# A change to a kernel

A Trainium2 kernel in Tile. Each change is traced through the code before it is run; then its result is given, and at the end why.

## The inputs

From the reference program:

~~~python
kernel_name = 'mk_flamingo_gated_d1_seqx_r8_662c69'
~~~

The reference program's inputs, by name, type and shape:

~~~text
x: float32 [16, 128, 256]
ctx_2048: float32 [16, 128, 256]
g_xattn: float32 [1]
g_ffn: float32 [1]
L0_xattn_Wq: float32 [256, 256]
L0_xattn_bq: float32 [256]
L0_xattn_Wkv: float32 [256, 512]
L0_xattn_bkv: float32 [512]
L0_xattn_Wp: float32 [256, 256]
L0_xattn_bp: float32 [256]
L0_ffn_router_w: float32 [32, 256]
L0_ffn_expert_bias: float32 [32]
L0_ffn_gate_w: float32 [32, 128, 256]
L0_ffn_up_w: float32 [32, 128, 256]
L0_ffn_down_w: float32 [32, 256, 128]
L0_ffn_shared_gate_w: float32 [128, 256]
L0_ffn_shared_up_w: float32 [128, 256]
L0_ffn_shared_down_w: float32 [256, 128]
~~~

## The kernel

This version passes the check below. Parts that the changes do not touch are left out, as marked.

~~~python
import math
from collections import deque
from contextlib import ExitStack
import concourse.bass as bass
import concourse.tile as tile
from concourse import mybir
from concourse.bass import ds, ts
from concourse.masks import make_identity, make_upper_triangular
from concourse._compat import with_exitstack
F32 = mybir.dt.float32
BF16 = mybir.dt.bfloat16
F16 = mybir.dt.float16
U8 = mybir.dt.uint8
I8 = mybir.dt.int8
# ... lines 15 to 18 left out
AX = mybir.AxisListType
PSUM = bass.MemoryType.PSUM
DRAM = bass.MemoryType.DRAM
P = 128
T = 2048
D = 256
H = 16
HD = 16
E = 32
TOPK = 4
NQB = T // P
NKB = T // P
# ... lines 31 to 38 left out
NB = 512
GROUPS = [4, 4]
PER = 2
# ... lines 42 to 51 left out
SIZE_A = 1024
PIECES = (("m1", 0), ("m1", 256), ("m0", 256))
CUTS = ((0, (0, 512, 1024)), (2, (0, 512, 1024)))
EXP_CUTS = ((0, 1024), (0, 512, 1024))
N_CUTS = sum(len(c) - 1 for _, c in CUTS)
N_EXP = sum(len(c) - 1 for c in EXP_CUTS)
LAT = 0.2
# ... lines 59 to 66 left out
class Part:
    def __init__(
        self, pe=0.0, act=0.0, dve=0.0, pool=0.0, dma=0.0, wait=0.0, either=False, res=(), after=None, bank=None, busy=None, flow=False
    ):
        self.pe, self.act, self.dve, self.pool, self.dma = pe, act, dve, pool, dma
        self.wait, self.either, self.res, self.after, self.bank = wait, either, res, after, bank
        self.busy, self.flow = pe if busy is None else busy, flow
def on_pe(t, **kw):
    return Part(pe=t, res=("psum",), **kw)
def on_dve(t, **kw):
    return Part(dve=t, **kw)
def on_act(t, **kw):
    return Part(act=t, **kw)
def on_any(n=256, times=1, **kw):
    return Part(act=times * act_time(n), dve=times * dve_time(n), either=True, **kw)
def other(wait=0.0, **kw):
    return Part(wait=wait, **kw)
class Op:
    def __init__(self, key, engine, time, deps, emit, prev):
        self.key, self.engine, self.time, self.deps = key, engine, time, deps
        self.emit, self.prev = emit, prev
class Work:
    ENGINES = ("pe", "act", "dve")
    def __init__(self):
        self.tasks = []
        self.free = {}
        self.now = {e: 0.0 for e in self.ENGINES + ("pool", "dma")}
        self.queues = {e: deque() for e in self.ENGINES}
        self.pending, self.ends = {}, {}
        self.last = {}
        self.banks = {}
        self.budget = {e: 0.0 for e in self.ENGINES}
        self.pe_busy = 0.0
        self.alone = False
        self.engine = "act"
        self.current = None
# ... lines 103 to 126 left out
        self.now[o.engine] = start + o.time
        self.ends[o.key] = o.engine, start + o.time
# ... lines 129 to 131 left out
    def add(self, gen, rank, at=None):
        t = {"gen": gen, "part": None, "rank": rank, "bank": None, "ready": 0.0, "busy": False}
        if at is None:
            at = self.current["ready"] if self.current else max(self.now[e] for e in self.ENGINES)
        t["ready"] = at
        self.tasks.append(t)
        self.tasks.sort(key=lambda t: t["rank"])
        self.fetch(t)
        return t
# ... lines 141 to 152 left out
        if p.after is not None and p.after not in self.ends:
            return False
        return all(self.free.get(r) for r in p.res)
# ... lines 156 to 158 left out
    def begin(self, t):
        p = t["part"]
        at = t["ready"]
        if p.after is not None and p.after in self.ends:
            at = max(at, self.ends[p.after][1] + LAT)
        bank = p.bank or t["bank"]
        if p.pe:
            if "psum" in p.res:
                at = max(at, min(self.bank_free(b[0], "pe") for b in self.free["psum"]))
            elif bank:
                at = max(at, self.bank_free(bank, "pe"))
# ... lines 170 to 180 left out
    def do_part(self, t, start, e, n):
# ... lines 182 to 188 left out
        if p.pool:
            self.now["pool"] = end = max(self.now["pool"], end + LAT * bool(e)) + p.pool
        ready = end
        if p.dma:
            end = self.transfer(end, p.dma)
        bank = p.bank or t["bank"]
        t["ready"] = ready if p.flow else end + LAT
        self.fetch(t)
        bank = bank if e != "pe" or p.bank else t["bank"]
        if bank and e:
            self.banks[bank] = e, start + n
    def transfer(self, at, n):
        self.now["dma"] = max(self.now["dma"], at + 1.4) + n
        return self.now["dma"] + 1.0
# ... lines 203 to 205 left out
    def run(self):
        while self.tasks or self.pending:
            memo = {}
            best = None
            heads = {}
            for e, q in self.queues.items():
                if q:
                    o = q[0]
                    heads[e] = start = self.op_start(o, memo)
                    if not any(d in self.pending for d in o.deps):
                        if best is None or start - 0.05 < best[0]:
                            best = start - 0.05, o, start, None, 0.0, 0.0
            for t in self.tasks:
                if not self.able(t):
                    continue
                start, e, n = self.begin(t)
                late = max(0.0, start + n - heads[e]) if e in heads else 0.0
                if late > 0.05 and late > self.budget[e]:
                    continue
                key = start - 0.2 + 0.03 * t["rank"]
                if best is None or key < best[0]:
                    best = key, t, start, e, n, late
            _, what, start, e, n, late = best
            if isinstance(what, Op):
                self.do_op(what, start)
            else:
                if late > 0.05:
                    self.budget[e] -= late
                self.do_part(what, start, e, n)
    def step(self, t):
        if not self.able(t):
            t = next(
                o for o in self.tasks
# ... lines 239 to 241 left out
    def finish(self, t):
        while t in self.tasks:
            self.step(t)
@with_exitstack
def flamingo_kernel(
    ctx: ExitStack,
    tc: tile.TileContext,
    x: bass.AP,
    ctx_t: bass.AP,
    g_xattn: bass.AP,
    g_ffn: bass.AP,
    wq: bass.AP,
    bq: bass.AP,
    wkv: bass.AP,
    bk: bass.AP,
    bv: bass.AP,
    wp: bass.AP,
    bp: bass.AP,
    router_t: bass.AP,
    expert_bias: bass.AP,
    experts: bass.AP,
    out: bass.AP,
):
    nc = tc.nc
    def pool(name, bufs, **kw):
        return ctx.enter_context(tc.tile_pool(name=name, bufs=bufs, **kw))
# ... lines 268 to 280 stand in the diff
    wordp = pool("wordp", N_WORDS)
    qk = pool("qk", 1)
    small = pool("small", 3)
    xs = pool("xs", 1)
# ... lines 285 to 299 stand in the diff
            free["psum"].append(self.at)
            if self.task:
                self.task["bank"] = None
    def evac(to, src, scale=None):
        if routed.engine == "act":
            if scale is None:
                nc.scalar.copy(to, src)
            else:
                nc.scalar.activation(to, src, AF.Copy, scale=scale)
        elif scale is None:
# ... lines 310 to 317 stand in the diff
    nc.vector.tensor_copy(identr, ident)
    ones3 = const.tile([3, P], BF16, name="ones3")
    nc.vector.memset(ones3, 1.0)
    bias3 = const.tile([3, 3 * D], BF16, name="bias3")
    neghalf = const.tile([P, 2], F32, name="neghalf")
    nc.vector.memset(neghalf, -0.5)
    ones2 = const.tile([P, 2], F16, name="ones2")
# ... lines 325 to 343 stand in the diff
                nc.vector.scalar_tensor_tensor(
                    bias3[:, ts(i, D)] if k == 2 else acc, src_k, one, acc, ALU.mult, ALU.add
                )
    kTs = [big.tile([P, T], F32R, tag="big", name=f"kT{i}") for i in range(H // 2)]
    qTb = [big.tile([P, H, P], F32R, tag="big", name=f"qT{i}") for i in range(N_QT)]
    for qT in qTb:
        nc.gpsimd.memset(qT.bitcast(F32), 0.0)
    v_sb = const.tile([P, NKB, D], F16, name="v_sb")
    v_off = const.tile([2, 4, D], BF16, name="v_off")
    v_step = const.tile([P, 2], F32, name="v_step")
    words = []
    for i in range(N_WORDS):
        w = wordp.tile([P, T], F16, tag="words", name=f"words{i}")
# ... lines 357 to 366 stand in the diff
        amax = small.tile([P, n, 1], F32, tag="amax", name=f"amax_{name}")
        nc.vector.tensor_reduce(amax, src, AX.X, ALU.max, apply_absolute_value=True)
        yield on_dve(0.08)
        step = small.tile([P, n, 1], F32, tag="step", name=f"step_{name}")
        nc.vector.tensor_scalar(step, amax, 1.0 / 127.0, 1e-8, ALU.mult, ALU.max)
        inv = small.tile([P, n, 1], F32, tag="inv", name=f"inv_{name}")
# ... lines 373 to 394 stand in the diff
    gates = const.tile([P, 2], F32, name="gates")
# ... lines 396 to 438 stand in the diff
            to[:, :, :, 0, :],
            hi.rearrange("p n (o d) -> p n o d", o=1).to_broadcast([P, 32, 2, HD]),
# ... lines 441 to 487 stand in the diff
                    ps[0:2, ts(g, P)], ones2, v_sb[:, 4 * g + i, ts(c2, P)],
# ... lines 489 to 499 stand in the diff
    def layernorm(src, to, nb, name):
        st = small.tile([P, nb, 6], F32, tag=f"st{nb}", name=f"st_{name}")
        mv = small.tile([P, nb, 2], F32, tag=f"mv{nb}", name=f"mv_{name}")
        for b in range(nb):
            yield on_dve(0.34)
            nc.vector.bn_stats(st[:, b, :], src[:, b, :])
        yield on_dve(0.1 * nb + 0.1, pool=0.75 + (not routed.alone) * 1.7 * nb)
        for b in range(nb):
# ... lines 508 to 512 left out
        if routed.alone:
            yield on_dve(0.3 * nb)
        for b in range(nb):
            linear().tensor_scalar(
                to[:, b, :], src[:, b, :], mv[:, b, 0:1], rstd[:, b : b + 1],
# ... lines 518 to 521 left out
    def turned(src, to):
        yield on_pe(0.22)
        ps = Piece()
        for c in range(2):
            nc.tensor.transpose(ps[:, ts(c, P)], src[:, ts(c, P)], ident)
        yield on_any()
        evac(to, ps[:, :].rearrange("p (c t) -> p c t", t=P))
        ps.give()
    qTs, tqs, sums, oraw = {}, {}, {}, {}
    def prepare(qb):
        yield other(dma=0.36)
        n = f"q{qb}"
        xq = xs.tile([P, 1, D], F32, tag="xq", name=f"x{n}")
        nc.sync.dma_start(xq, x_p[:, qb : qb + 1, :])
        xn = qk.tile([P, 1, D], F32, tag="xn", name=f"xn{n}")
        yield from layernorm(xq, xn, 1, n)
        xnT = qk.tile([P, 2, P], F32, tag="xnT", name=f"xnT{n}")
        yield from turned(xn[:, 0, :], xnT)
        yield on_pe(1.0)
        ps = Piece()
        nc.tensor.matmul(ps[:, :], ones3, bias3[:, ts(1, D)], start=True, stop=False)
        for c in range(2):
# ... lines 544 to 550 stand in the diff
        yield on_dve(0.2, pool=3.4)
        hi = qk.tile([P, H, HD], F32, tag="hi", name=f"hi_{n}")
        nc.vector.tensor_scalar(
            hi.bitcast(I32), tq.bitcast(I32), HIGH12, None, ALU.bitwise_and
        )
        qp = qk.tile([P, H, 4, HD], F32R, tag="qp", name=f"qp{qb}")
        for i in range(2):
            nc.gpsimd.tensor_copy(qp[:, :, i, :], hi)
            nc.gpsimd.tensor_tensor(qp[:, :, 2 + i, :], tq, hi, ALU.subtract)
        tqs[qb] = qp
    def turn_queries(qb):
        qT = qTb[qb % N_QT]
        q2 = tqs[qb].rearrange("p (j e) i d -> p j (e i d)", e=2)
        for g in range(4):
            yield on_pe(0.12)
            ps = Piece()
            pr = ps[:, :].bitcast(F32R)
            for j in range(2):
                nc.tensor.transpose(pr[:, ts(j, P)], q2[:, 2 * g + j, :], identr)
            yield on_any(256, times=2)
            for e in range(2):
                pp = slice(64 * e, 64 * e + 64)
                evac(qT[pp, 4 * g + e : 4 * g + 4 : 2, :], pr[pp].rearrange("p (j q) -> p j q", q=P))
            ps.give()
        free["qp"].append(0)
        qTs[qb] = qT
    mxs, nTs = {}, {}
    def place(u, c):
        a = SIZE_A
        return (f"a{u % 2}" if c == 0 else "x"), (T - a if c else a), (a if c else 0)
    touched = {}
    def touch(key, ins, a, b):
        before = touched.setdefault(key, deque(maxlen=8))
        for other_ins, a2, b2 in before:
            if (b <= a2 or b2 <= a) and ins.ins.engine != other_ins.ins.engine:
                tc.declare_no_dep(ins.ins, other_ins.ins, reason="another bank of PSUM")
        before.append((ins, a, b))
    def minima(u):
        return mxs[u - u % N_MX][:, u % N_MX, :]
    def scores(u, c, i):
        qb, h = divmod(u, H)
        key, n, k0 = place(u, c)
        e = i * NB
        ins = nc.tensor.matmul(
            psum[key][:, ds(e, NB)], qTs[qb][:, h, :], kTs[h // 2][:, ds(k0 + e, NB)],
            start=True, stop=True,
        )
        touch(key, ins, e, e + NB)
    def minimum(u, c, i):
        key, n, k0 = place(u, c)
        if c == 0 and i == 0 and u % N_MX == 0:
            mxs[u] = small.tile([P, N_MX, 5], F32, tag="mx", name=f"mx{u}", bufs=2)
        first, cuts = CUTS[c]
        a, b = cuts[i : i + 2]
        k = first + i
        ins = nc.vector.tensor_scalar(
            unread[k][:, : b - a], psum[key][:, a:b], LOG255, None,
# ... lines 608 to 610 left out
    def bias(u):
        mx = minima(u)
        nc.vector.tensor_reduce(mx[:, 4:5], mx[:, :N_CUTS], AX.X, ALU.min)
    def exponential(u, c, i):
        qb, h = divmod(u, H)
        key, n, k0 = place(u, c)
        if qb % 2 == 0 and h == 0 and c == 1 and i == 0:
            sums[qb // 2] = small.tile([P, 2, H, N_EXP], F32, tag="sums", name=f"sums{qb}")
# ... lines 619 to 622 left out
        ins = nc.scalar.activation(
            o, psum[key][:, a:b], AF.Exp, bias=minima(u)[:, 4:5], scale=-1.0,
            accum_out=sums[qb // 2][:, qb % 2, h, j : j + 1],
        )
        touch(key, ins, a, b)
    def turn_dma(u):
        nT = nts.tile([P, NKB, P], F16, tag="nT", name=f"nT{u}")
        nc.sync.dma_start_transpose(nT, words[u % N_WORDS])
        nTs[u] = [nT[:, kb, :] for kb in range(NKB)]
    def products(u):
        qb, h = divmod(u, H)
        ps = psum["m0"]
        hs = ts(h, HD)
        o = ps[:, ts(u % 4, HD)]
        nT = nTs.pop(u)
        for g in range(4):
            nc.tensor.matmul(o, negk, v_off[:, g, hs], start=(g == 0), stop=False)
            for kb in range(4 * g, 4 * g + 4):
                nc.tensor.matmul(o, nT[kb], v_sb[:, kb, hs], start=False, stop=(kb == NKB - 1))
    def keep_warm(n):
        for i in range(n):
            nc.tensor.matmul(
                psum["m0"][:, 64:PIECE], warm[:, :P], warm[:, 64:], start=True, stop=True
            )
    def keep_products(u):
        qb, h = divmod(u, H)
        if qb % 2 == 0 and h == 1:
            while qb // 2 - 2 in oraw:
                routed.step(finishing[0])
            oraw[qb // 2] = xs.tile([P, 2, D], F32, tag="oraw", name=f"oraw{qb}", bufs=2)
        evac(
            oraw[qb // 2][:, qb % 2, ds((h - 1) * HD, 2 * HD)],
            psum["m0"][:, ds((u - 1) % 4 * HD, 2 * HD)],
        )
    groups = []
    for g, npair in enumerate(GROUPS):
# ... lines 659 to 661 left out
        groups.append(dict(
# ... lines 663 to 665 left out
            h=dram.tile([nt, D], F32, name=f"h{g}"),
            y=dram.tile([(E + nov) * P, D], F32, name=f"y{g}"),
            u=const.tile([P, 2 * npair, E], F32, name=f"u{g}"),
            acc=const.tile([P, E], BF16, name=f"acc{g}"),
            base=dram.tile([npair, P, 2, D], F32, name=f"base{g}"),
        ))
    def group_of(pr):
        return next(g for g in groups if g["p0"] <= pr < g["p0"] + g["np"])
    upper = const.tile([P, P], BF16, name="upper")
    uppere = const.tile([E, E], BF16, name="uppere")
    onesb = const.tile([P, P], BF16, name="onesb")
    onesh = const.tile([E, P], F16, name="onesh")
    e_cap = const.tile([P, E], F32, name="e_cap")
    ecol = const.tile([E, 1], F32, name="ecol")
    pcol = const.tile([P, 1], F32, name="pcol")
# ... lines 681 to 686 stand in the diff
        nc.vector.tensor_tensor(uf, uf, ident, ALU.add)
        nc.vector.tensor_copy(uppere, uf[0:E, 0:E])
        nc.vector.memset(onesb, 1.0)
        nc.vector.memset(onesh, 1.0)
        nc.vector.memset(ones4, 1.0)
        it = tmp.tile([P, P], I32, tag="it", name="it")
        nc.gpsimd.iota(it, [[1, P]], base=0, channel_multiplier=0)
        nc.vector.tensor_copy(jrow, it)
        nc.vector.tensor_scalar(e_cap, jrow[:, :E], float(CAP), None, ALU.mult)
        ip = tmp.tile([P, 1], I32, tag="ip", name="ip")
        nc.gpsimd.iota(ip, [[0, 1]], base=0, channel_multiplier=1)
        nc.vector.tensor_copy(pcol, ip)
        nc.vector.tensor_copy(ecol, pcol[0:E, :])
        zero = tmp.tile([P, E * CAP * 2 // P // 8], F32, tag="zero", name="zero")
        nc.vector.memset(zero, 0.0)
        for g in groups:
            nc.vector.memset(g["acc"], 0.0)
            for i in range(8):
                n = E * CAP // 8
                nc.sync.dma_start(
                    g["slots"][ds(i * n, n), :].rearrange("(p n) d -> p (n d)", p=P), zero
                )
# ... lines 709 to 714 stand in the diff
        for i in range(N_WTS):
            new_weights([moe.tile([P, 3 * D], F32, name=f"w{i}_{c}") for c in range(PER)])
        for i in range(N_QUAD):
            new_quad(moe.tile([P, 2, PER, D], F32, name=f"quad{i}"))
        free["out"].append(moe.tile([P, 2, D], F32, name="out0"))
    def new_weights(ws):
        free["w"].append(ws)
    def new_quad(two):
        n = next(quad_names)
        free["quad"].append((two, const.tile([P, PER, 2], F32, name=f"tb{n}")))
    quad_names = iter(range(100))
    def new_big():
        two = big.tile([P, PER, 3 * D], F32, tag="big", name=f"wb{len(free['w'])}")
        new_weights([two[:, c] for c in range(PER)])
    def after_attention():
        for i in range(N_NT):
            new_quad(nts.tile([P, 2, PER, D], F32, tag="nT", name=f"quadt{i}"))
        for i in range(N_WORDS):
            free["out"].append(wordp.tile([P, 2, D], F32, tag="words", name=f"outw{i}"))
    sel = const.tile([P, 2, E + 8], F32, name="sel")
    nc.gpsimd.memset(sel[:, :, E:], FAR)
    def finish(pr):
        yield on_dve(0.2, dma=0.01)
        fin = late["fin"]
        g = group_of(pr)
        def f(name):
            return fin.tile([P, 2, D], F32, tag="f", name=f"{name}{pr}")
        xf = xs.tile([P, 2, D], F32, tag="xf", name=f"xf{pr}")
        nc.sync.dma_start(xf, x_p[:, ts(pr, 2), :])
        sm = sums.pop(pr)
        r = small.tile([P, 2 * H, 1], F32, tag="r", name=f"r{pr}")
        s2 = sm.rearrange("p b h c -> p (b h) c")
        nc.vector.tensor_reduce(r, s2, AX.X, ALU.add)
        yield on_dve(0.4, pool=1.1)
# ... lines 749 to 751 left out
        nc.gpsimd.tensor_tensor(
            o.rearrange("p b (h d) -> p (b h) d", d=HD),
            oraw.pop(pr).rearrange("p b (h d) -> p (b h) d", d=HD),
            r.to_broadcast([P, 2 * H, HD]),
# ... lines 756 to 758 left out
        for b in range(2):
            yield from turned(o[:, b, :], oT[:, b])
        for b in range(2):
            yield on_pe(1.0)
            ps = Piece()
            nc.tensor.matmul(ps[:, :], ones3, bias3[:, ts(2, D)], start=True, stop=False)
# ... lines 765 to 768 left out
            yield on_dve(0.35)
            nc.vector.tensor_tensor(xf[:, b, :], ps[:, :], xf[:, b, :], ALU.add)
            ps.give()
        hn = f("hn")
        yield from layernorm(xf, hn, 2, f"h{pr}")
        nc.sync.dma_start(
            g["h"][ds((pr - g["p0"]) * 2 * P, 2 * P), :].rearrange("(b p) d -> p b d", p=P), hn
        )
        hT = f("hT").rearrange("p b (c t) -> p b c t", c=2)
        for b in range(2):
            yield from turned(hn[:, b, :], hT[:, b])
        ps = None
        for b in range(2):
            yield on_pe(0.87, busy=0.1) if b == 0 else Part(pe=0.87, busy=0.1)
            ps = ps or Piece()
            for c in range(2):
                nc.tensor.matmul(
                    ps[:, ts(b, E)], hT[:, b, c, :], wr_sb[:, c, :],
                    start=(c == 0), stop=(c == 1),
                )
        yield from route(pr, g, ps)
        yield from expert(
            [hT[:, b] for b in range(2)], [shared_w] * 2, [f("cl"), f("tm")], shared_sum(pr, xf)
        )
        nc.sync.dma_start(g["base"][pr - g["p0"]], xf)
# ... lines 794 to 815 left out
        yield on_act(0.36, pool=0 if routed.alone else 1.9)
# ... lines 817 to 839 left out
    def route(pr, g, ps):
# ... lines 841 to 850 left out
        nc.scalar.activation(ex, ab, AF.Exp, scale=-1.0)
# ... lines 852 to 871 left out
        for _ in range(3):
# ... lines 873 to 892 left out
        yield on_dve(0.2, pool=0.3)
# ... lines 894 to 901 left out
        yield on_dve(0.25, pool=0.3)
# ... lines 903 to 907 left out
        ps = Piece()
        acc = g["acc"]
# ... lines 910 to 915 left out
        yield on_dve(0.2, pool=1.2)
# ... lines 917 to 973 left out
    def plan(g):
# ... lines 975 to 980 left out
        ps = Piece()
        nc.tensor.matmul(ps[0:E, :P], g["acc"], onesb, start=True, stop=True)
# ... lines 983 to 991 left out
        ps = Piece()
# ... lines 993 to 1018 left out
        ps = Piece()
# ... lines 1020 to 1023 left out
        at = const.tile([1, 2, nov], I32, name=f"at{n}")
# ... lines 1025 to 1046 left out
        yield on_dve(0.8, pool=2.0)
# ... lines 1048 to 1068 left out
    def quad(g, q):
        n = f"{g['i']}_{q}"
        yield other(dma=0.12, res=("quad",))
        token = free["quad"].pop(0)
        two, tb = token
# ... lines 1074 to 1077 left out
        yield other(pool=2.2, dma=0.73)
# ... lines 1079 to 1084 left out
        while q not in g["ws"]:
            yield other(wait=0.5)
        routed.current["ready"] = max(routed.current["ready"], g["ws"][q][1])
        ws, _ = g["ws"].pop(q)
# ... lines 1089 to 1100 left out
    def load_weights():
        for g in groups:
            for q in range((E + g["nov"]) // PER):
                while q * PER >= E and "at" not in g:
                    yield other(wait=1.0)
                yield other(dma=2.2, res=("w",))
                ws = free["w"].pop(0)
                for c in range(PER):
                    t0 = q * PER + c
                    row = t0 * P if t0 < E else at_tile(g, 0, t0 - E)
                    nc.sync.dma_start(ws[c], experts[ds(row, P), :])
                g["ws"][q] = ws, routed.current["ready"]
    def experts_of(g):
        while g["open"]:
            yield other(wait=1)
        nq = (E + g["nov"]) // PER
        live = []
        for q in range(nq):
            while sum(t in routed.tasks for t in live) >= MOST:
                yield other(wait=1)
            live.append(routed.add(quad(g, q), 3))
        routed.add(collect(g, live), 5)
    def collect(g, live):
        while any(t in routed.tasks for t in live):
            yield other(wait=1)
        p0 = 0
        while p0 < g["np"]:
            n = max(1, min(len(free["out"]), g["np"] - p0))
            accs = []
            for pi in range(p0, p0 + n):
                yield other(dma=0.73, res=("out",))
                acc = free["out"].pop(0)
                accs.append(acc)
                nc.sync.dma_start(acc, g["base"][pi])
            for k in range(TOPK):
                for pi, acc in enumerate(accs, p0):
                    for b in range(2):
                        yield other(pool=1.1, dma=0.4, flow=len(accs) > 1)
                        nc.gpsimd.indirect_dma_start(
                            out=acc[:, b, :], out_offset=None, in_=g["y"][:, :],
# ... lines 1141 to 1145 left out
            for pi, acc in enumerate(accs, p0):
                yield other(dma=0.73)
                nc.sync.dma_start(out_p[:, ts(g["p0"] + pi, 2), :], acc)
                free["out"].append(acc)
            p0 += n
    ready = deque()
    def expert_work():
        while ready:
            yield from experts_of(ready[0])
# ... lines 1155 to 1157 left out
    def finish_work():
        while done:
            pr = done[0]
            yield from finish(pr)
            g = group_of(pr)
            if pr == g["p0"] + g["np"] - 1:
                yield from plan(g)
                ready.append(g)
# ... lines 1166 to 1168 left out
    def run(gen):
        try:
            while True:
                next(gen)
        except StopIteration as e:
            return e.value
    stack = ctx.enter_context(ExitStack())
    stack.enter_context(
        tc.manual_schedule(
            engines={
                mybir.EngineType.PE, mybir.EngineType.Activation, mybir.EngineType.DVE,
                mybir.EngineType.SP, mybir.EngineType.Pool,
# ... lines 1181 to 1211 stand in the diff
    def exp_time(c, i):
        a, b = EXP_CUTS[c][i : i + 2]
        return (172 + b - a) / 1200 + 0.09
    def max_time(c, i):
        a, b = CUTS[c][1][i : i + 2]
        return dve_time(b - a)
    def first_scores(u):
        if u % H == 0 and u // H in turn_q:
            routed.finish(turn_q.pop(u // H))
        scores(u, 0, 0)
    def last_scores(u):
        scores(u, 1, 1)
        qb, h = divmod(u, H)
        if qb == NQB - 1 and h % 2:
            new_big()
        if h == H - 1 and qb + 2 < NQB:
            routed.finish(preps.pop(qb + 2))
            turn_q[qb + 2] = routed.add(turn_queries(qb + 2), 1)
    def first_exponential(u):
# ... lines 1231 to 1237 stand in the diff
        i = len(EXP_CUTS[0]) - 2
        exponential(u, 0, i)
        while u - produced[0] >= N_NT:
            routed.step(pv_task)
        turn_dma(u)
        routed.ends[("t", u)] = "dma", routed.transfer(routed.now["act"], 1.79) + MARGIN
        if u == units - 1:
            routed.alone = True
            free["psum"] += [(k, at) for k in ("a0", "a1", "x") for at in (0, NB)]
            for i in range(N_QT):
                new_big()
    def warm_scores(u):
        scores(u, 0, 1)
        n = math.ceil((WARM - routed.pe_busy) / 0.08)
        if n > 0:
            keep_warm(n)
            routed.now["pe"] += n * 0.08
        routed.pe_busy = 0.0
    produced = [0]
    def all_products():
        for u in range(units):
            yield Part(pe=0.5, after=("t", u), bank="m0", busy=0.15)
            products(u)
            produced[0] = u + 1
            if u == units - 1:
                after_attention()
            if u % 2 == 1:
                yield Part(act=0.08, dve=0.1, either=True, bank="m0")
                keep_products(u)
                if u % (2 * H) == 2 * H - 1:
                    done.append(u // (2 * H))
                    if len(done) == 1:
# ... lines 1270 to 1276 stand in the diff
        mx, ma = len(CUTS[1][1]) - 1, len(CUTS[0][1]) - 1
        def a_scores(u):
            if u >= units:
                return
            dep = [("ea", u - 2, na - 1)]
            op(("sa", u, 0), "pe", 0.213, dep, partial_op(first_scores, u))
            op(("sa", u, 1), "pe", 0.213, dep, partial_op(warm_scores, u))
            for i in range(ma):
                op(("ma", u, i), "dve", max_time(0, i), [("sa", u, 1 if i or ma == 1 else 0)],
                   partial_op(minimum, u, 0, i))
        def x_scores(u):
# ... lines 1288 to 1295 left out
            op(("bias", u), "dve", 0.2, [], partial_op(bias, u))
# ... lines 1297 to 1299 left out
        for u in range(units):
            for i in range(nx):
                op(("ex", u, i), "act", exp_time(1, i), [("bias", u), ("t", u - N_WORDS)],
                   partial_op(*((exponential, u, 1, i) if i else (first_exponential, u))))
            for i in range(na):
                op(("ea", u, i), "act", exp_time(0, i), [("bias", u)],
# ... lines 1306 to 1310 left out
    routed.run()
    stack.close()
def kernel(**inputs):
    import numpy as np
    import concourse.bacc as bacc
    from concourse.bass_utils import run_bass_kernel_spmd
    a = {k: np.asarray(v) for k, v in inputs.items()}
    B, S, _ = a["x"].shape
# ... lines 1319 to 1325 left out
    gate_up = np.concatenate([gate, up], axis=-1).reshape(E + 1, P, 2 * D)
    down = np.swapaxes(all_experts("down_w", "shared_down_w"), -1, -2)
    bkv = a["L0_xattn_bkv"]
    arrays = {
        "x": a["x"].reshape(T, D),
        "ctx_t": chunks(a["ctx_2048"].reshape(T, D)),
        "g_xattn": a["g_xattn"],
        "g_ffn": a["g_ffn"],
        "wq": a["L0_xattn_Wq"],
        "bq": a["L0_xattn_bq"],
        "wkv": a["L0_xattn_Wkv"],
        "bk": bkv[:D],
        "bv": bkv[D:].reshape(2, P).T,
        "wp": a["L0_xattn_Wp"],
        "bp": a["L0_xattn_bp"],
        "router_t": chunks(a["L0_ffn_router_w"]),
        "expert_bias": a["L0_ffn_expert_bias"],
        "experts": np.concatenate([gate_up, down], axis=-1).reshape((E + 1) * P, 3 * D),
    }
    arrays = {f"in_{k}": np.ascontiguousarray(v) for k, v in arrays.items()}
    nc = bacc.Bacc("TRN2", target_bir_lowering=False, num_devices=1)
    args = [
        nc.dram_tensor(k, v.shape, mybir.dt.from_np(v.dtype), kind="ExternalInput").ap()
        for k, v in arrays.items()
    ]
    args.append(nc.dram_tensor("out_x", (T, D), F32, kind="ExternalOutput").ap())
# ... lines 1352 to 1355 left out
~~~

## The check

Each version is built for the chip and then run in the instruction-level simulator with its race detector on. The run must end, and the outputs must be finite and agree with the reference within bounds. A version can fail by a data race, a semaphore race, a deadlock, NaN or inf, wrong values, a read of memory that it has not written, or a refusal by the build. The simulator fills memory that was never written with NaN and refuses most reads of bytes that still belong to an earlier tile. Tile gives a tile its slot at its first write; tiles of one tag take their slots in the order in which the code first writes them, while other ready work may be reordered; a deadlock over slots is found when the kernel is built. The race detector takes semaphore waits and drains, with what follows from them, as order. Queue order serves between TensorE's matmuls and transposes, except in the row-tile case below; on another engine it does not order a compute instruction's write after an earlier compute instruction's read, whatever the distance. It also counts as data races, when nothing orders them, two engines on one PSUM bank and 32-partition quadrant, reads included; two matmuls from different row tiles of one tiling mode into one bank and quadrant; and two Pool instructions in which different Q7 cores both read or both write the same 16 partitions, the cores being counted from each operand's start partition. A wait on an engine's compute instruction covers its earlier compute instructions. Most reads of SBUF or PSUM bytes last written under another tensor's name are refused, padding included.

## Change 1, to the kernel above

~~~diff
--- before.py
+++ after.py
@@ -268,13 +268,7 @@
     x_p = x.rearrange("(n p) d -> p n d", p=P)
     out_p = out.rearrange("(n p) d -> p n d", p=P)
     const = pool("const", 1)
-    psum_pool = pool("psum", 1, space=PSUM)
-    psum = {
-        k: psum_pool.tile([P, n], F32, name=f"ps_{k}")
-        for k, n in (
-            ("a0", SIZE_A), ("a1", SIZE_A), ("x", T - SIZE_A), ("m0", NB), ("m1", NB),
-        )
-    }
+    psum = {}
     dram = pool("dram", 1, space=DRAM)
     big = pool("big", H // 2 + N_QT)
     nts = pool("nts", N_NT)
@@ -285,15 +279,15 @@
     routed = Work()
     free = routed.free
     PIECE = D
-    free.update(psum=list(PIECES), qp=[0], w=[], quad=[], out=[])
+    free.update(psum=[], qp=[0], w=[], quad=[], out=[])
     class Piece:
-        def __init__(self):
+        def __init__(self, n=PIECE):
             self.at = min(free["psum"], key=lambda p: routed.bank_free(p[0], "pe"))
             free["psum"].remove(self.at)
             self.task = routed.current
             if self.task:
                 self.task["bank"] = self.at[0]
-            self.tile = psum[self.at[0]][:, ds(self.at[1], PIECE)]
+            self.tile = psum[self.at[0]][:, ds(self.at[1], n)]
         def __getitem__(self, key):
             return self.tile[key]
         def give(self):
@@ -310,8 +304,30 @@
             nc.vector.tensor_copy(to, src)
         else:
             nc.vector.tensor_scalar(to, src, scale, None, ALU.mult)
+    kv_stack = ExitStack()
+    kv = kv_stack.enter_context(tc.tile_pool(name="kv", bufs=1))
+    first = kv_stack.enter_context(tc.tile_pool(name="first", bufs=1, space=PSUM))
+    for i in range(8):
+        psum[f"k{i}"] = first.tile([P, NB], F32, name=f"ps_k{i}")
+        free["psum"].append((f"k{i}", 0))
+    warm = const.tile([P, PIECE], BF16, name="warm")
+    nc.vector.memset(warm, 1.0)
     bv_sb = const.tile([P, 2], F32, name="bv_sb")
+    wk_sb = kv.tile([P, 2, D], F32, name="wk_sb")
+    wv_sb = kv.tile([P, 2, D], F32, name="wv_sb")
+    ctx_sb = [kv.tile([P, 2, NB], F32, name=f"ctx{j}") for j in range(4)]
+    b3 = [kv.tile([3, D], F32, name=f"b{i}") for i in range(2)]
+    wq_sb = const.tile([P, 2, D], F32, name="wq_sb")
+    wkv_c = wkv.rearrange("(c p) f -> p c f", p=P)
+    nc.scalar.dma_start(b3[0], bk.partition_broadcast(3))
+    nc.sync.dma_start(wk_sb, wkv_c[:, :, :D])
+    for j in range(4):
+        (nc.sync if j % 2 else nc.scalar).dma_start(ctx_sb[j], ctx_t[:, :, ts(j, NB)])
+        if j == 0:
+            nc.scalar.dma_start(b3[1], bq.partition_broadcast(3))
+            nc.sync.dma_start(wq_sb, wq.rearrange("(c p) f -> p c f", p=P))
     nc.scalar.dma_start(bv_sb, bv)
+    nc.sync.dma_start(wv_sb, wkv_c[:, :, D:])
     ident = const.tile([P, P], F32, name="ident")
     make_identity(nc, ident)
     identr = const.tile([P, P], F32R, name="identr")
@@ -325,19 +341,19 @@
     nc.vector.memset(ones2, 1.0)
     negk = const.tile([2, P], BF16, name="negk")
     nc.vector.memset(negk, -1024.0)
-    def split_bias(i, src, scale, tmp):
-        b = tmp.tile([3, D], F32, tag="b", name=f"b{i}")
-        nc.scalar.dma_start(b, src.partition_broadcast(3))
+    def split_bias(i, b, acc, t, scale):
+        yield on_dve(0.4)
         if scale is not None:
             nc.vector.tensor_scalar(b, b, scale, None, ALU.mult)
-        t = tmp.tile([3, 2, D], BF16, tag="bt", name=f"bt{i}")
-        acc = tmp.tile([3, D], F32, tag="bacc", name=f"bacc{i}")
         for k in range(3):
             one = ident[0:3, k : k + 1]
             if k < 2:
+                yield on_dve(0.35)
                 nc.vector.tensor_copy(t[:, k, :], b)
+                yield on_dve(0.35)
                 nc.vector.tensor_tensor(b, b, t[:, k, :], ALU.subtract)
             src_k = t[:, k, :] if k < 2 else b
+            yield on_dve(0.35)
             if k == 0:
                 nc.vector.tensor_scalar(acc, src_k, one, None, ALU.mult)
             else:
@@ -357,10 +373,8 @@
         nc.gpsimd.memset(w, 1024.0)
         words.append(w)
     between = const.tile([1, 1], F32, name="between")
-    warm = const.tile([P, PIECE], BF16, name="warm")
-    nc.gpsimd.memset(warm, 1.0)
     unread = [const.tile([P, n], U8, name=f"unread{i}") for i, n in enumerate((512, 512, 512, 512))]
-    def quantised(src, at, name):
+    def quantised(src, ti, tq, name):
         n = src.shape[1]
         f = n * HD / 960
         yield on_dve(f + 0.06)
@@ -373,22 +387,9 @@
         yield on_dve(0.17)
         nc.vector.reciprocal(inv, step)
         yield on_dve(f + 0.06)
-        ti = at.tile([P, n, HD], I8, tag="ti", name=f"ti_{name}")
         nc.vector.tensor_tensor(ti, src, inv.to_broadcast([P, n, HD]), ALU.mult)
         yield on_dve(f + 0.06)
-        tq = at.tile([P, n, HD], F32, tag="tq", name=f"tq_{name}")
         nc.vector.tensor_tensor(tq, ti, step.to_broadcast([P, n, HD]), ALU.mult)
-        return tq
-    kv_stack = ExitStack()
-    kv = kv_stack.enter_context(tc.tile_pool(name="kv", bufs=1))
-    wkv_sb = kv.tile([P, 2, 2 * D], F32, name="wkv_sb")
-    nc.sync.dma_start(wkv_sb, wkv.rearrange("(c p) f -> p c f", p=P))
-    ctx_sb = kv.tile([P, 2, T], F32, name="ctx_sb")
-    for j in range(4):
-        (nc.sync if j % 2 else nc.scalar).dma_start(
-            ctx_sb[:, :, ts(j, 512)], ctx_t[:, :, ts(j, 512)]
-        )
-    wq_sb = const.tile([P, 2, D], F32, name="wq_sb")
     wp_sb = const.tile([P, 2, D], F32, name="wp_sb")
     wr_sb = const.tile([P, 2, E], F32, name="wr_sb")
     eb_sb = const.tile([P, E], F32, name="eb_sb")
@@ -396,43 +397,63 @@
     tgate = const.tile([P, 2], F32, name="tgate")
     shared_w = const.tile([P, 3 * D], F32, name="shared_w")
     shared_p = const.tile([P, 1], F32, name="shared_p")
-    def weights():
-        nc.sync.dma_start(wq_sb, wq.rearrange("(c p) f -> p c f", p=P))
+    def first_weights():
+        bacc = kv.tile([3, D], F32, name="bacc")
+        bterm = kv.tile([3, 2, D], BF16, name="bterm")
+        yield from split_bias(0, b3[0], bacc, bterm, None)
+        yield on_dve(0.35)
         nc.vector.tensor_scalar(wq_sb, wq_sb, -0.25, None, ALU.mult)
-        split_bias(1, bq, -0.25, kv)
+        yield from split_bias(1, b3[1], bacc, bterm, -0.25)
     def late_weights():
+        yield other(dma=2.5)
+        two = late["fin"].tile([3, 2, D], F32, tag="f", name="b2")
+        bterm = late["fin"].tile([3, 2, D], BF16, tag="f", name="bterm2")
+        b = two[:, 0, :]
+        nc.sync.dma_start(b, bp.partition_broadcast(3))
         nc.sync.dma_start(wp_sb, wp.rearrange("(c p) f -> p c f", p=P))
         nc.sync.dma_start(wr_sb, router_t)
         nc.sync.dma_start(eb_sb, expert_bias.partition_broadcast(P))
         nc.sync.dma_start(gates[:, 0:1], g_xattn.partition_broadcast(P))
         nc.sync.dma_start(gates[:, 1:2], g_ffn.partition_broadcast(P))
         nc.sync.dma_start(shared_w, experts[ds(E * P, P), :])
+        yield on_act(0.2)
         nc.scalar.activation(tgate, gates, AF.Tanh)
+        yield on_dve(0.07)
         nc.vector.tensor_scalar(shared_p, tgate[:, 1:2], 0.5, None, ALU.mult)
         for c in range(2):
+            yield on_dve(0.35)
             nc.vector.tensor_scalar(
                 wp_sb[:, c, :], wp_sb[:, c, :], v_step[:, c : c + 1], tgate[:, 0:1],
                 ALU.mult, ALU.mult,
             )
-        split_bias(2, bp, tgate[0:3, 0:1], kv)
-    def bank(i):
-        return psum[("a0", "a1", "x")[i // 2]][:, ts(i % 2, NB)]
-    def keys_product(hg, tg, ps):
+        yield from split_bias(2, b, two[:, 1, :], bterm, tgate[0:3, 0:1])
+    free.update(ks=[0] * 3, kp=[0] * 2)
+    def keys(hg, tg):
+        n = f"k{hg}_{tg}"
+        yield on_pe(2.0)
+        ps = Piece(NB)
         for t in range(4):
             o = ps[:, ts(t, P)]
             nc.tensor.matmul(o, ones3, bias3[:, ds(hg * P, P)], start=True, stop=False)
             for c in range(2):
                 nc.tensor.matmul(
-                    o, ctx_sb[:, c, ts(4 * tg + t, P)], wkv_sb[:, c, ts(hg, P)],
+                    o, ctx_sb[tg][:, c, ts(t, P)], wk_sb[:, c, ts(hg, P)],
                     start=False, stop=(c == 1),
                 )
-    def keys_split(hg, tg, ps):
-        n = f"k{hg}_{tg}"
-        tq = run(quantised(ps.rearrange("p (r d) -> p r d", d=HD), kv, n))
-        hi = kv.tile([P, 32, HD], F32, tag="hi", name=f"hi_{n}")
+        yield other(res=("ks",))
+        free["ks"].pop()
+        two = nts.tile([P, 2, 32, HD], F32, tag="nT", name=f"two{n}")
+        ti = kv.tile([P, 32, HD], I8, tag="ti", name=f"ti{n}", bufs=3)
+        tq, hi = two[:, 0], two[:, 1]
+        yield from quantised(ps[:, :].rearrange("p (r d) -> p r d", d=HD), ti, tq, n)
+        ps.give()
+        yield on_dve(0.35)
         nc.vector.tensor_scalar(
             hi.bitcast(I32), tq.bitcast(I32), HIGH12, None, ALU.bitwise_and
         )
+        yield other(res=("kp",))
+        free["kp"].pop()
+        yield on_act(0.95, pool=2.6)
         kp = kv.tile([P, 4, 8, 64], F32R, tag="kp", name=f"kp{n}", bufs=2)
         to = kp.rearrange("p t h (r i d) -> p (t h) r i d", i=2, d=HD)
         nc.scalar.copy(
@@ -441,47 +462,69 @@
         )
         nc.gpsimd.tensor_tensor(to[:, :, 0, 1, :], tq, hi, ALU.subtract)
         nc.gpsimd.tensor_copy(to[:, :, 1, 1, :], to[:, :, 0, 1, :])
-        return kp
-    def keys_turn(hg, tg, kp, banks):
+        free["ks"].append(0)
+        left = [4]
         for j in range(4):
-            ps = bank(banks[j]).bitcast(F32R)
-            for t in range(4):
-                nc.tensor.transpose(
-                    ps[:, ts(t, P)], kp[:, t, ts(j, 2), :].rearrange("p h w -> p (h w)"), identr
-                )
-            (nc.vector.tensor_copy if j == 3 else nc.scalar.copy)(
-                kTs[4 * hg + j][:, ts(tg, 512)], ps
+            routed.add(turn_keys(hg, tg, kp, j, left), 0)
+    def turn_keys(hg, tg, kp, j, left):
+        yield on_pe(0.25)
+        ps = Piece(NB)
+        pr = ps[:, :].bitcast(F32R)
+        for t in range(4):
+            nc.tensor.transpose(
+                pr[:, ts(t, P)], kp[:, t, ts(j, 2), :].rearrange("p h w -> p (h w)"), identr
             )
-    def values(c2, banks):
+        left[0] -= 1
+        if not left[0]:
+            free["kp"].append(0)
+        yield on_any(NB)
+        evac(kTs[4 * hg + j][:, ts(tg, NB)], pr)
+        ps.give()
+    def values(c2):
+        yield other(res=("kp",))
+        free["kp"].pop()
         vT = kv.tile([P, T], F32, tag="kp", name=f"vT{c2}", bufs=2)
         amax = small.tile([P, 4], F32, tag="vamax", name=f"vamax{c2}")
         for j in range(4):
-            ps = bank(banks[j])
+            yield on_pe(0.87)
+            ps = Piece(NB)
             for c in range(2):
                 nc.tensor.matmul(
-                    ps, wkv_sb[:, c, ds(D + c2 * P, P)], ctx_sb[:, c, ts(j, 512)],
+                    ps[:, :], wv_sb[:, c, ts(c2, P)], ctx_sb[j][:, c, :],
                     start=(c == 0), stop=(c == 1),
                 )
-            nc.scalar.activation(
-                vT[:, ts(j, 512)], ps, AF.Identity, bias=bv_sb[:, c2 : c2 + 1]
-            )
-        for j in range(4):
+            yield on_any(NB)
+            if routed.engine == "act":
+                nc.scalar.activation(
+                    vT[:, ts(j, NB)], ps[:, :], AF.Identity, bias=bv_sb[:, c2 : c2 + 1]
+                )
+            else:
+                nc.vector.tensor_scalar(
+                    vT[:, ts(j, NB)], ps[:, :], bv_sb[:, c2 : c2 + 1], None, ALU.add
+                )
+            ps.give()
+            yield on_dve(0.6)
             nc.vector.tensor_reduce(
-                amax[:, j : j + 1], vT[:, ts(j, 512)], AX.X, ALU.max,
+                amax[:, j : j + 1], vT[:, ts(j, NB)], AX.X, ALU.max,
                 apply_absolute_value=True,
             )
+        yield on_dve(0.4)
         am = small.tile([P, 1], F32, tag="vam", name=f"vam{c2}")
         nc.vector.tensor_reduce(am, amax, AX.X, ALU.max)
         step = v_step[:, c2 : c2 + 1]
         nc.vector.tensor_scalar(step, am, 1.0 / 127.0, 1e-8, ALU.mult, ALU.max)
         inv = small.tile([P, 1], F32, tag="vinv", name=f"vinv{c2}")
         nc.vector.reciprocal(inv, step)
-        vi = kv.tile([P, T], I8, tag="hi", name=f"vi{c2}")
+        yield on_dve(1.25)
+        vi = nts.tile([P, T], I8, tag="nT", name=f"vi{c2}")
+        nc.vector.tensor_scalar(vi, vT, inv, None, ALU.mult)
+        free["kp"].append(0)
+        yield on_dve(1.15, dma=1.8)
         vb = nts.tile([P, T], F16, tag="nT", name=f"vb{c2}")
-        nc.vector.tensor_scalar(vi, vT, inv, None, ALU.mult)
         nc.vector.tensor_copy(vb, vi)
         nc.sync.dma_start_transpose(v_sb[:, :, ts(c2, P)], vb)
-    def value_sums(c2, ps):
+        yield on_pe(0.9)
+        ps = Piece(NB)
         for g in range(4):
             for i in range(4):
                 nc.tensor.matmul(
@@ -489,11 +532,16 @@
                     start=(i == 0), stop=(i == 3),
                 )
         s4 = ps[0:2, :].rearrange("p (g d) -> p g d", d=P)
+        yield on_dve(0.6)
         hi = kv.tile([2, 4, P], BF16, tag="vhi", name=f"vhi{c2}")
         nc.vector.tensor_copy(hi, s4)
+        yield on_dve(0.6)
         lo = kv.tile([2, 4, P], F32, tag="vlo", name=f"vlo{c2}")
         nc.vector.tensor_tensor(lo, s4, hi, ALU.subtract)
+        ps.give()
+        yield on_dve(0.6)
         nc.vector.tensor_scalar(lo, lo, ident[0:2, 1:2], None, ALU.mult)
+        yield on_dve(0.6)
         nc.vector.scalar_tensor_tensor(
             v_off[:, :, ts(c2, P)], hi, ident[0:2, 0:1], lo, ALU.mult, ALU.add
         )
@@ -544,7 +592,9 @@
             nc.tensor.matmul(
                 ps[:, :], xnT[:, c, :], wq_sb[:, c, :], start=False, stop=(c == 1)
             )
-        tq = yield from quantised(ps[:, :].rearrange("p (r d) -> p r d", d=HD), qk, n)
+        ti = qk.tile([P, H, HD], I8, tag="ti", name=f"ti_{n}")
+        tq = qk.tile([P, H, HD], F32, tag="tq", name=f"tq_{n}")
+        yield from quantised(ps[:, :].rearrange("p (r d) -> p r d", d=HD), ti, tq, n)
         ps.give()
         yield other(res=("qp",))
         free["qp"].pop()
@@ -681,6 +731,7 @@
     ones4 = const.tile([P, TOPK], F32, name="ones4")
     jrow = const.tile([P, P], F32, name="jrow")
     def moe_constants(tmp):
+        yield on_dve(1.7, pool=1.0, dma=6.0)
         uf = tmp.tile([P, P], F32, tag="uf", name="uf")
         make_upper_triangular(nc, uf, 1.0, diag=False)
         nc.vector.tensor_copy(upper, uf)
@@ -709,6 +760,12 @@
     late = {}
     def open_late():
         kv_stack.close()
+        assert not routed.tasks and len(free["psum"]) == 8
+        main = pool("psum", 1, space=PSUM)
+        psum.clear()
+        for k, n in (("a0", SIZE_A), ("a1", SIZE_A), ("x", T - SIZE_A), ("m0", NB), ("m1", NB)):
+            psum[k] = main.tile([P, n], F32, name=f"ps_{k}")
+        free["psum"][:] = PIECES
         late["fin"] = pool("fin", 2)
         late["rt"] = pool("rt", 1)
         moe = pool("moe", 1)
@@ -1181,31 +1238,27 @@
             }
         )
     )
-    split_bias(0, bk, None, kv)
-    weights()
-    moe_constants(kv)
-    steps = [(hg, tg) for hg in range(2) for tg in range(4)]
-    keys_product(0, 0, bank(0))
-    turn = None
-    first = prepare(0)
-    for i, (hg, tg) in enumerate(steps):
-        if i + 1 < len(steps):
-            keys_product(*steps[i + 1], bank((i + 1) % 2))
-        kp = keys_split(hg, tg, bank(i % 2))
-        if turn:
-            keys_turn(*turn)
-        turn = (hg, tg, kp, (2, 3, 4, 5))
-    run(first)
-    keys_turn(*turn)
-    run(turn_queries(0))
-    run(prepare(1))
-    run(turn_queries(1))
+    def first_queries():
+        yield from prepare(0)
+        yield from turn_queries(0)
+    for i in range(60):
+        nc.tensor.matmul(psum["k7"][:, :PIECE], warm[:, :P], warm, start=True, stop=True)
+    routed.add(first_weights(), -1, 3.0)
+    for hg in range(2):
+        for tg in range(4):
+            routed.add(keys(hg, tg), 1, 4.0 + 1.6 * tg)
+    routed.add(first_queries(), 2, 5.0)
     for c2 in range(2):
-        values(c2, (0, 1, 2, 3))
-    for c2 in range(2):
-        value_sums(c2, bank(4 + c2))
-    late_weights()
+        routed.add(values(c2), 3, 10.0)
+    routed.add(moe_constants(kv), 4, 10.0)
+    routed.run()
     open_late()
+    def second_queries():
+        yield from prepare(1)
+        yield from turn_queries(1)
+    turn_q = {1: routed.add(second_queries(), 1)}
+    preps = {}
+    routed.add(late_weights(), 2)
     routed.add(load_weights(), 3, 0.0)
     units = NQB * H
     alone_from = units - 1
@@ -1231,7 +1284,9 @@
         qb, h = divmod(u, H)
         rate = MOE_RATE if u >= SWITCH else RATE
         routed.tick(rate)
-        if h == 0 and qb + 2 < NQB and qb + 2 not in preps:
+        if u == H // 2 and 1 in turn_q:
+            routed.finish(turn_q.pop(1))
+        if h == (0 if qb else H // 2) and qb + 2 < NQB:
             preps[qb + 2] = routed.add(prepare(qb + 2), 1)
         exponential(u, 1, 0)
     def last_exponential(u):
@@ -1270,7 +1325,6 @@
                         finishing[:] = [routed.add(finish_work(), 2)]
     def partial_op(f, *a):
         return lambda: f(*a)
-    preps, turn_q = {}, {}
     def attention():
         op = routed.op
         nx, na = len(EXP_CUTS[1]) - 1, len(EXP_CUTS[0]) - 1
~~~

### Trace

1. The diff, hunk by hunk.
 - `psum` becomes an empty dict, and the permanent PSUM pool goes.
 - `free["psum"]` starts empty, and `Piece` takes a width.
 - Pools `kv` and `first` (eight `k0`..`k7` tiles of [128, 512] F32, one bank each) open early. `warm` moves to a DVE memset. Loads are issued into `wk_sb`, `wv_sb`, four `ctx` tiles, `b3` and `wq_sb`.
 - `split_bias` becomes a generator and still writes `bias3` at `k == 2`.
 - `quantised` takes its `ti` and `tq` from the caller.
 - `weights` becomes the generator `first_weights`; `late_weights` becomes a generator using tag "f" of `fin`.
 - `keys_*` become the generators `keys` and `turn_keys`, with tokens `ks` (3) and `kp` (2). `values` absorbs `value_sums`.
 - `prepare` allocates `ti`/`tq` in `qk`; `moe_constants` becomes a generator.
 - `open_late` closes `kv_stack` and opens the main PSUM pool.
 - The straight-line start becomes tasks on `routed`, drained by `routed.run()`. The second query block moves into the attention loop.

2. PSUM space. Eight tiles of 512 × 4 = 2048 B are 8 banks, all of PSUM. The main set is 1024 + 1024 + 1024 + 512 + 512 fp32 = 4096 × 4 = 16 KiB, again 8 banks. Are both alive at once? `kv_stack.close()` precedes `main = pool(...)`, and the assertion asks for 8 free pieces and no tasks. `psum.clear()` removes the old names, and the first matmuls into the new ones use `start=True`. This closes.

3. Warm matmuls. `psum["k7"][:, :PIECE]` takes 256 columns from `warm` [128, 256] BF16. `nc.vector.memset(warm, 1.0)` writes it earlier in the code. They stay in one bank on TensorE, and nobody reads the result. A later `Piece` on k7 restarts with `start=True`. No fault.

4. Token tour for `keys`. Eight tasks share 3 `ks` and 2 `kp`. A task pops `ks`, writes `two` (2·32·16·4 = 4096 B, the size of an `nT` slot: 16·128·2 = 4096 B), pops `kp`, writes `kp` and returns `ks`. The fourth `turn_keys` returns `kp` after its last transpose is emitted. Eight pieces exist, and tasks blocked on `ks` may hold up to eight of them while `turn_keys` needs one. With 3 `ks` holders each returning its bank after `quantised`, banks come back before `kp` is asked for. `values` needs `kp` too, and takes its bank only afterwards. No closed cycle appears in the printed lines. `vT` is 2048·4 = 8192 B, and `kp` is 4·8·64·4 = 8192 B, one tag with matching size.

5. Operands. `pr = ps[:, :].bitcast(F32R)` matches the query code's form. `evac` reads PSUM on ACT or DVE only. The Pool instructions in `keys` read `tq`, `hi` and `kp` in SBUF. The DVE arm in `values` adds `bv_sb` as a [128, 1] scalar. These are legal; the Trainium skill's PSUM page bars only GpSimd and DMA from PSUM.

6. Who writes `bias3` before `keys` reads it? Previously `split_bias(0, ...)` and `weights()` ran in full ahead of `keys_product(0, 0, ...)`. Now the writer is `first_weights`, added with rank -1 and ready time 3.0. The reader is `keys`, whose first matmul is `nc.tensor.matmul(o, ones3, bias3[:, ds(hg * P, P)], start=True, ...)`, added at `4.0 + 1.6 * tg`. Neither task names the other: `on_pe(2.0)` carries only `res=("psum",)`, with no `after`. The order of emission therefore depends on the model clock alone.

7. The clock by hand. `add` calls `fetch`, so each task holds its first part. `do_part` sets `t["ready"] = ... end + LAT`, LAT 0.2, and then fetches, which emits the code up to the next yield. The choice is the least `start - 0.2 + 0.03 * rank`.
 - `first_weights`, part 1: start 3.0, key 2.77, 0.4 long, next ready 3.6.
 - Part 2: key 3.37, 0.35 long; this emits `tensor_copy(t[:, 0, :], b)`; next ready 4.15.
 - Part 3: start 4.15, key 3.92.
 - `keys(0, 0)`: start 4.0, key 4.0 - 0.2 + 0.03 = 3.83.
 3.83 is below 3.92, so `keys(0, 0)` is taken. Its code runs through `Piece(NB)` and all twelve matmuls, the bias matmuls included.

8. Could something hold `keys(0, 0)` back? The eight pieces are free and no bank has been used. `now["pe"]` is still 0, because the 60 warm matmuls are emitted without charging it. The op queues are empty, so `heads` has no lateness test. Part of `begin` is left out, but a start later than `max(at, now)` has no printed source. The margin is wide: `split_bias(0)` has one part of 0.4 and seven of 0.35, so even without LAT its last write lies beyond 3.0 + 2.85 = 5.85, and with LAT it ends near 7.45.

9. What the emitted order means. `bias3` is written only by the `k == 2` branch `bias3[:, ts(i, D)] if k == 2 else acc`, and after part 2 not even the first `acc` exists. Tile takes dependencies in the order of the code, so the later `bias3` write becomes a write after this read, and nothing makes the matmul wait for it. `bias3` is a `const` tile with no other writer. Columns 0..127 are read while never written.

10. Remaining places. `wq_sb` and `bias3[:, 256:512]` for `prepare(0)` hang on the same clock, but layernorm and a DMA delay that reader. `late_weights` needs about six microseconds of model time, and `finish(0)` comes only after 32 units. `b2` and `bterm2` fit the two "f" slots (2048 B and 1024 B).

11. Forecast. The certain fault is the early bias matmul of `keys(0, 0)`, fixed by the build-time ordering rather than by chip timing. It is a read of `bias3` before any write to it. The unwritten read is met first.

Verdict before the run: it reads memory that it has not written, or goes out of bounds (chance of passing: 12 in 100).

### Result

The version read memory that it had not written, or went out of bounds.

~~~text
RuntimeError: Attempt to read data for sbuf tensor bias3_123 (id: 20) accessed memory that's uninitialized
~~~

## Trying a fix

Steps 6, 7 and 9 found it: `bias3_123` is the `const` tile `bias3`, which the first bias matmul of `keys(0, 0)` reads before `split_bias(0, ...)` writes it. The order must rest on a named event, not on the clock; step 10's readers in `prepare` and `finish` need one too.

~~~diff
--- before.py
+++ after.py
@@ -402,7 +402,9 @@
         bterm = kv.tile([3, 2, D], BF16, name="bterm")
         yield from split_bias(0, b3[0], bacc, bterm, None)
+        routed.ends[("b3", 0)] = "dve", routed.now["dve"]
         yield on_dve(0.35)
         nc.vector.tensor_scalar(wq_sb, wq_sb, -0.25, None, ALU.mult)
         yield from split_bias(1, b3[1], bacc, bterm, -0.25)
+        routed.ends[("b3", 1)] = "dve", routed.now["dve"]
     def late_weights():
         yield other(dma=2.5)
@@ -428,8 +430,9 @@
             )
         yield from split_bias(2, b, two[:, 1, :], bterm, tgate[0:3, 0:1])
+        routed.ends[("b3", 2)] = "dve", routed.now["dve"]
     free.update(ks=[0] * 3, kp=[0] * 2)
     def keys(hg, tg):
         n = f"k{hg}_{tg}"
-        yield on_pe(2.0)
+        yield on_pe(2.0, after=("b3", 0))
         ps = Piece(NB)
         for t in range(4):
@@ -586,5 +589,5 @@
         xnT = qk.tile([P, 2, P], F32, tag="xnT", name=f"xnT{n}")
         yield from turned(xn[:, 0, :], xnT)
-        yield on_pe(1.0)
+        yield on_pe(1.0, after=("b3", 1) if qb == 0 else None)
         ps = Piece()
         nc.tensor.matmul(ps[:, :], ones3, bias3[:, ts(1, D)], start=True, stop=False)
@@ -792,5 +795,5 @@
     nc.gpsimd.memset(sel[:, :, E:], FAR)
     def finish(pr):
-        yield on_dve(0.2, dma=0.01)
+        yield on_dve(0.2, dma=0.01, after=("b3", 2) if pr == 0 else None)
         fin = late["fin"]
         g = group_of(pr)
~~~

`able` refuses a part whose `after` key is missing from `ends`, and each key is entered only once its `bias3` columns, and for key 1 also the scaled `wq_sb`, are written in code order. The writers wait for none of the readers, so no cycle arises. All eight `keys` tasks now start later and closer together, which shifts the use of `ks`, `kp` and the `nT` slots; a slot deadlock or a race hidden by the first fault remains possible. Chance of passing: 72 in 100.

The patched version passed the check.

The pass confirms that the version passes the check once the `bias3` writes precede their reads, and that no slot deadlock or race was reported in the patched version; it was not run on a chip. The `after` keys cure the fault and keep the start as tasks. In `keys` and `prepare` they give up nothing that the data allowed. The guard in `finish` is coarser: it stands before a load and a reduction that do not read `bias3`. The try's "closer together" does not follow from the printed code: each first part of `keys` takes 2.0 on PE while two become ready every 1.6, so they queued one behind another without the patch too. The run does not prove the guards in `prepare` and `finish` needed.

## Why change 1 failed

The deciding rule is Tile's: it orders accesses as they are emitted, so an earlier-emitted read waits for no later write. Before the change, `split_bias(0, bk, None, kv)` and `weights()` ran to their ends before `keys_product`, so no key was needed.

The scheduler refuses a part while `p.after not in self.ends`, so an entry made after the last write puts the write first in the emitted order, and Tile adds the wait.

On a chip (not run) the matmul would add whatever bytes SBUF held as the key bias, so it would be harmed too.

The trace in hindsight. The forecast was right. Step 7 decided it: 3.83 against 3.92 recounts exactly.

Three false numbers, none bearing on the verdict. Step 8, "ends near 7.45": with no other DVE work in between, the eighth slice ends at 3.0 + 2.85 + 7 × 0.2 = 7.25; 7.45 is the next ready time. Step 10, "about six microseconds of model time": 6.32 is the bare sum of the parts; with the transfer's 1.4 and 1.0 and a LAT per part it is at least 11. Step 4, "up to eight" pieces held by tasks blocked on `ks`: a task is blocked only while three others hold the tokens, so at most five of the eight are blocked.

The result fits step 8's assumption that left-out lines of `begin` did not hold `keys(0, 0)` back, but does not settle it, since the message does not name the reader. Nor does the pass, because the patched version guards the `bias3` readers in `keys`, `prepare` and `finish` together.

To carry over. When straight-line setup becomes tasks ordered by a cost-model clock, check for every tile shared between tasks that something firmer than a start time, such as a token, an `after` key or a `routed.run()` that drains the writer first, makes its writer be emitted before its first reader.
